# A change to a kernel

A Trainium2 kernel in raw Bass. Each change is traced through the code before it is run; then its result is given, and at the end why.

## The inputs

From the reference program:

~~~python
kernel_name = 'mk_adaln_attn_ffn_d1_seqx_r4_c9ca4f'
~~~

The reference program's inputs, by name, type and shape:

~~~text
x: float32 [4, 512, 512]
fside_BxSxS_0: float32 [4, 512, 512]
cond_512: float32 [4, 128]
L0_cond_w: float32 [512]
L0_cond_u: float32 [512]
L0_attn_ln1_g: float32 [512]
L0_attn_ln1_b: float32 [512]
L0_attn_ln2_g: float32 [512]
L0_attn_ln2_b: float32 [512]
L0_attn_tm_w: float32 [512]
L0_attn_tm_u: float32 [512]
L0_attn_tm_mu_r: float32 [512]
L0_attn_tm_mu_k: float32 [512]
L0_attn_tm_mu_v: float32 [512]
L0_attn_tm_Wr: float32 [512, 512]
L0_attn_tm_Wk: float32 [512, 512]
L0_attn_tm_Wv: float32 [512, 512]
L0_attn_tm_Wout: float32 [512, 512]
L0_attn_cm_mu_r: float32 [512]
L0_attn_cm_mu_k: float32 [512]
L0_attn_cm_Wr: float32 [512, 512]
L0_attn_cm_Wk: float32 [512, 512]
L0_attn_cm_Wv: float32 [512, 512]
L0_cond2_w: float32 [512]
L0_cond2_u: float32 [512]
L0_ffn_gate_w: float32 [32, 512]
L0_ffn_gate_bias: float32 [32]
L0_ffn_fc1_w: float32 [256, 512]
L0_ffn_fc2_w: float32 [512, 256]
L0_ffn_w1: float32 [32, 256, 256]
L0_ffn_w2: float32 [32, 256, 256]
L0_ffn_shared_up_w: float32 [1024, 512]
L0_ffn_shared_down_w: float32 [512, 1024]
~~~

## The kernel

This version passes the check below. Parts that the changes do not touch are left out, as marked.

~~~python
import math
from contextlib import ExitStack
import concourse.bass as bass
from concourse import mybir
F32 = mybir.dt.float32
ALU = mybir.AluOpType
ACT = mybir.ActivationFunctionType
AX = mybir.AxisListType
P = 128
VECTORS = ['cond_w', 'cond2_w', 'cond_u', 'cond2_u', 'tm_u', 'ln1_g', 'ln1_b', 'ln2_g', 'ln2_b',
           'mu_r', 'mu_k', 'mu_v', 'cm_mu_r', 'cm_mu_k']
SQUARES = ['Wr', 'Wk', 'Wv', 'Wout', 'cWr', 'cWk', 'cWv']
# ... lines 13 to 27 left out
def build(nc, A):
    B, C, T = A['xT'].shape
    K = C // P
    E = A['gateT'].shape[1]
    LAT = A['fc1T'].shape[1]
    KL = LAT // P
    INTER = A['w1T'].shape[2]
    KI = INTER // P
    SH = A['upT'].shape[1]
    KS = SH // P
    TT = T // P
    NT = B * TT
    G = 4
# ... lines 41 to 51 left out
    with ctx:
        limit = 212800 // 4
        arena = ctx.enter_context(nc.sbuf_tensor("arena", [P, limit], F32))
        psum = ctx.enter_context(nc.psum_tensor("banks", [P, 8, 512], F32))
        top = [0]
        def place(*dims):
# ... lines 58 to 65 left out
            return v.rearrange(f"p ({' '.join(names)}) -> p {' '.join(names)}",
                               **{c: d for c, d in zip(names, dims)})
# ... lines 68 to 83 left out
        MIXES = ['mu_r', 'mu_k', 'mu_v', 'cm_mu_r', 'cm_mu_k']
# ... lines 85 to 88 left out
        W = {n: place(K, C) for n in SQUARES}
        H = place(K, T)
        MR, MK, MV = (place(K, T) for _ in range(3))
        NR, NK = (place(K, T) for _ in range(2))
# ... lines 93 to 99 left out
        XF = place(K, T)
        RS, TMP = (place(T) for _ in range(2))
        decay, scratch32 = (TMP[:, n * 32:n * 32 + 2 * K * B].rearrange("p (w k b) -> p w k b", w=2, k=K) for n in range(2))
        def side(b, m):
            if isinstance(b, int) and b == B - 1:
# ... lines 105 to 107 left out
            return XA[:, m - 2] if isinstance(b, int) and b == B - 2 else NK[:, m - 2]
        def side_made(b, m):
            if isinstance(b, int) and b >= B - 2:
                return 8 * (B - 1) + K * (b - B + 2) + m + 1
            return 8 * (b + 1) + ORDER.index((1, m)) + 1
        def direct(b):
            return isinstance(b, int) and b >= B - 2
# ... lines 115 to 123 left out
        Q2 = place(2, T)
        ZROW = place(ROW)
        ZEROS, ZEROED = 20, 2 * RING
        RKV = ((0, 1, 2), (3, 4, 7))
        O_BANK = (0, 1, 3, 4)
        def mix_banks(b):
            if isinstance(b, int) and b == B - 1:
                return dict(k2=(3, 4, 0, 1), r2=(7, 2, 3, 4), v2=(0, 1, 7, 2))
            return dict(k2=(0, 1, 3, 4), r2=(2, 7, 0, 1), v2=(3, 4, 2, 7))
        def V(name, k):
            return vec[:, VECTORS.index(name), k:k + 1]
        DECAY = psum[:, 6, 0:2 * K * B].rearrange("p (w k b) -> p w k b", w=2, k=K)
        STAT = psum[:, 5, :]
        def dcol_of(table, it):
            return table[:, it['w'], it['k'], bass.ds(it['b'], 1)]
        def column(table, name, k):
            return table[:, MIXES.index(name), k:k + 1]
        def mixed(which):
            return (MIXES[:3], (MR, MK, MV)) if which == 1 else (MIXES[:2:-1], (NK, NR))
        def bank(n):
            return psum[:, n, :]
        S = {n: sem(n) for n in '''
            params_loaded ones_ready cond_summed cond_ready rest_ready log_exp columns_ready
            keys_clipped keys_exp bonus_exp ev_ready euv_ready fwd_done bwd_done den_ready num_ready inv_ready scaled_by_inv fin_done
            gates_ready
            k_loaded0 k_loaded1
            first_x_loaded xa_loaded sigx_ready y_tile
            z1_ready sq1_ready mean1_done var1_done rs1_ready norm1_ready own1_ready mix1_ready
            z2_ready sq2_ready mean2_done var2_done rs2_ready norm2_ready own2_ready mix2_ready mix_columns shifts_ready
            r_mm k_mm v_mm o_mm r2_mm k2_mm v2_mm
            r_evac k_evac v_evac o_evac r2_evac k2_evac k2_ready v2_evac
            xf_loaded x_summed
            xnew_ready xnew_sig xs_ready xs_stored0 xs_stored1
            dve_step act_step sp_settled
            up_loaded down_loaded down_step fg_loaded bias_loaded fg_mm logits_copied rows_copied sig_ready
            selected ranked routed ident_ready slots_zeroed sums_zeroed zero_ready scattered
            weighed up_mm up_relu up_ready down_mm down_evac w1_loaded w2_loaded
            xg_loaded0 xg_loaded1 xg_loaded2 xg_loaded3 meta_ready
# ... lines 162 to 164 left out
        w_loaded = {n: sem("loaded_" + n) for n in SQUARES}
# ... lines 166 to 168 left out
        def item(i, half, b, k, w, par):
            return dict(i=i, half=half, b=b, k=k, w=w, par=par, prev=None)
        first_items = [item(k, k // 2, 0, k, 0, k % 2) for k in range(K)]
        ORDER = [(1, 0)] + [(0, k) for k in range(K)] + [(1, k) for k in range(1, K)]
        def body_items(b):
            return [item(8 * b + j, 4 * b + j // 2, b - 1 if w else b + 1, k, w, j % 2)
                    for j, (w, k) in enumerate(ORDER)]
        second_items = [item(K + k, (K + k) // 2, 1, k, 0, k % 2) for k in range(K)]
        last_items = [item(8 * (B - 1) + j, 4 * (B - 1) + j // 2, B - 2 + j // K, j % K, 1, j % 2) for j in range(8)]
        def view(dram, b):
            return dram[b].rearrange("(k p) t -> p k t", p=P)
# ... lines 180 to 199 left out
        GS, GM, OFF = (place(NT, G) for _ in range(3))
# ... lines 201 to 243 left out
        after = top[0]
# ... lines 245 to 254 left out
        def ld(sp, dst, name):
            return sp.dma_start(dst, A[name].rearrange("(k p) d -> p k d", p=P))
        def pair(dram, i):
            return dram[bass.ds(2 * i, 2)].rearrange("c p d -> p c d")
        def xg_load(sp, i, q, h):
            if not (isinstance(i, int) and i < 4):
# ... lines 261 to 270 left out
        def part2_early_sp(sp, bs):
            if 0 in bs:
                sp.wait_ge(S['v_mm'], 4 * B)
                ld(sp, FG[:, :, 0:LAT], 'fc1T').then_inc(S['fg_loaded'], 16)
                ld(sp, FG[:, :, LAT:], 'gateT').then_inc(S['fg_loaded'], 16)
                sp.dma_start(BIAS, A['bias'].partition_broadcast(P)).then_inc(S['bias_loaded'], 16)
            for q in range(2):
                sp.wait_ge(S[f'xs_stored{q}'], stored(bs[-1]))
            for b in bs:
                sp.dma_start(XS[:, b], view(xs_dram, b)).then_inc(xs_in[b], 16)
        def part2_sp(sp):
            front_done(sp)
            sp.wait_ge(S['sums_zeroed'], 16 * ZEROED)
            down = A['downT'].rearrange("(k p) d -> p k d", p=P)
            sp.dma_start(DOWNW[:, 0:KS - 2], down[:, 0:KS - 2]).then_inc(S['down_loaded'], 16)
            sp.dma_start(DOWNT, down[:, KS - 2:]).then_inc(S['down_loaded'], 16)
            w1 = A['w1T'].rearrange("e (k p) i -> p e k i", p=P)
            w2 = A['w2T'].rearrange("e (k p) i -> p e k i", p=P)
# ... lines 289 to 329 left out
            for b in range(B):
                for m in range(K):
                    sp.wait_ge(S['out_ready'], 4 * b + m + 1)
                    sp.dma_start(view(A['out'], b)[:, m, :], XN[:, b, m]).then_inc(S['out_stored0'], 16)
# ... lines 334 to 424 left out
        def part2_pe(pe):
            def product(out, w, x, m, kt):
                for k in range(kt):
                    ins = pe.matmul(out, w[:, k, m * P:(m + 1) * P], x[k], start=(k == 0), stop=(k == kt - 1))
                return ins
            def up(n):
# ... lines 431 to 437 left out
                product(bank(n % 2), UPW, [XS[:, b, k] for k in range(K)], m, K).then_inc(S['up_mm'], 1)
# ... lines 439 to 472 left out
            def t1(i, q, h):
                pe.wait_ge(S[f'xg_loaded{q}'], 16 * h + 16)
                if not (isinstance(i, int) and i < 2):
# ... lines 476 to 481 left out
            def m1(i, q, h, e):
                pe.wait_ge(S['xT_copied'], i + 1)
                if not (isinstance(i, int) and i < 2):
# ... lines 485 to 491 left out
            def t2(i, q, h):
                pe.wait_ge(S['h_ready'], i + 1)
                if not (isinstance(i, int) and i < 2):
# ... lines 495 to 500 left out
            def m2(i, q, h, e):
                pe.wait_ge(S['hT_copied'], i + 1)
                if not (isinstance(i, int) and i < 2):
# ... lines 504 to 548 left out
            def fc2(b, between):
                pe.wait_ge(S['yT_ready'], KL * (b + 1))
                for m in range(K):
                    if b:
                        pe.wait_ge(S['out_ready'], 4 * (b - 1) + m + 1)
                    product(bank((7, 0, 1, 2)[m]), FC2, [YL[:, b % 2, k] for k in range(KL)], m, KL)\
                        .then_inc(S['fc2_mm'], 1)
                    if m == 2:
                        between()
# ... lines 558 to 562 left out
        def part2_act(act, step):
# ... lines 564 to 583 left out
            def relu(i, q, h):
                act.wait_ge(S['m1_mm'], i + 1)
                if not (isinstance(i, int) and i < 2):
# ... lines 587 to 589 left out
            def hT(i, q, h):
                act.wait_ge(S['t2_mm'], i + 1)
                if not (isinstance(i, int) and i < 2):
# ... lines 593 to 595 left out
            def result(i, q, h):
                act.wait_ge(S['m2_mm'], i + 1)
                if not (isinstance(i, int) and i < 4):
# ... lines 599 to 622 left out
        def part2_dve(dve, step):
# ... lines 624 to 646 left out
            own = GS.rearrange("p n (g o) -> p n g o", o=1).to_broadcast([P, NT, G, G])
            other = GS.rearrange("p n (o g) -> p n o g", o=1).to_broadcast([P, NT, G, G])
            dve.tensor_tensor(RK, other, own, ALU.is_gt)
            did(dve.tensor_tensor(RE, other, own, ALU.is_equal))
# ... lines 651 to 721 left out
            def xT(i, q, h):
                dve.wait_ge(S['t1_mm'], i + 1)
                if not (isinstance(i, int) and i < 2):
# ... lines 725 to 742 left out
            def four(h, last):
                for q in range(4):
                    if not (last and q > 1):
                        xT(4 * h + q + 2, (q + 2) % 4, h + (q + 2) // 4)
# ... lines 747 to 749 left out
            xT(0, 0, 0)
            meta(0, 0)
            xT(1, 1, 0)
# ... lines 753 to 794 left out
        def _(sp):
            for q in range(2):
                sp.sem_inc(S[f'xs_stored{q}'], 16)
            sp.dma_start(vec, A['vectors'].rearrange("p (v k) -> p v k", k=K)).then_inc(S['params_loaded'], 16)
            sp.dma_start(condT, A['condT']).then_inc(S['params_loaded'], 16)
            def settle():
                sp.sem_inc(S['sp_settled'], 1)
            def load_key(it):
                par = it['par']
                if not (isinstance(it['i'], int) and it['i'] < 2):
                    sp.wait_ge(S['euv_ready'], it['i'] - 1)
                settle()
                sp.dma_start(KV[:, par], view(A['fT'], it['b'])[:, it['k'], :]).then_inc(S[f'k_loaded{par}'], 16)
            def load_x(b):
                if not (isinstance(b, int) and b == 1):
                    sp.wait_ge(S['y_tile'], 4 * b)
                settle()
                sp.dma_start(XA, view(A['xT'], b)).then_inc(S['xa_loaded'], 16)
            def load_x_again(b):
                sp.dma_start(XF, view(A['xT'], b)).then_inc(S['xf_loaded'], 16)
            def store_xs(b, m):
                sp.wait_ge(S['xs_ready'], 4 * b + m + 1)
                settle()
                sp.dma_start(view(xs_dram, b)[:, m, :], side(b, m)).then_inc(S[f'xs_stored{m % 2}'], 16)
# ... lines 819 to 831 left out
            def iteration(b, prev, nxt, items, following):
                for n, it in enumerate(items):
                    nx = items[n + 1] if n + 1 < len(items) else following
                    if nx is not None:
                        load_key(nx)
                    if prev and n == 0:
                        load_x_again(b - 1)
                    if not prev and n == 0:
                        sp.wait_ge(S['zero_ready'], 2)
                    if nxt:
                        zero_slots(8 * b + n - 4 if prev else n)
                    else:
                        zero_sums(n // 2, n % 2)
                    if nxt and n == 1:
                        load_x(b + 1)
                if not nxt:
                    sp.wait_ge(S['x_summed'], K * (B - 1))
                    load_x_again(b)
# ... lines 850 to 865 stand in the diff
            iteration(B - 1, True, False, last_items, None)
            sp.wait_ge(S['r2_mm'], 4 * B)
            ld(sp, UPW, 'upT').then_inc(S['up_loaded'], 16)
            part2_sp(sp)
        @block.gpsimd
        def _(pool):
            def mid(it):
                i, par = it['i'], it['par']
                pool.wait_ge(S['keys_exp'], i + 1)
                pool.tensor_tensor(EV, EK, KV[:, par], ALU.mult).then_inc(S['ev_ready'], 1)
            def post(it):
                i, par = it['i'], it['par']
                pool.wait_ge(S['euv_ready'], i + 1)
                pool.tensor_tensor(F[:, par, 0], F[:, par, 0], EUV, ALU.add).then_inc(S['num_ready'], 1)
                pool.wait_ge(S['inv_ready'], i + 1)
                pool.tensor_tensor(F[:, par, 1], F[:, par, 1], INV, ALU.mult)
                pool.wait_ge(S['num_ready'], i + 1)
                pool.tensor_tensor(F[:, par, 0], F[:, par, 0], INV, ALU.mult).then_inc(S['scaled_by_inv'], 1)
            def gate_product(b, m):
                pool.wait_ge(S['k_evac'], 4 * b + m + 1)
# ... lines 886 to 892 stand in the diff
                    if adds and 3 <= n < 3 + K:
                        add_x(b - 1, n - 3)
                    for m in gates.get(n, ()):
                        gate_product(b, m)
                    if nx is not None:
                        mid(nx)
                    post(it)
                for m in gates.get(len(items), ()):
                    gate_product(b, m)
            def add_x(b, m):
                if m == 0:
                    pool.wait_ge(S['z2_ready'], b + 1)
                    pool.wait_ge(S['xf_loaded'], 16 * (b + 1))
                whole = XN[:, bass.ds(b, 1), m].rearrange("p o t -> p (o t)")
                pool.tensor_tensor(whole, whole, XF[:, m], ALU.add).then_inc(S['x_summed'], 1)
            pool.wait_ge(S['zero_ready'], 1)
            pool.iota(ZROW[:, AT_TOKEN:AT_TOKEN + 1], pattern=[[0, 1]], base=B * T, channel_multiplier=1,
                      allow_small_or_imprecise_dtypes=True).then_inc(S['zero_ready'], 1)
            mid(first_items[0])
            slots(first_items, second_items[0])
            slots(second_items, body_items(1)[0], 0, FIRST)
            with pool.Fori(1, B - 1) as b:
                slots(body_items(b), body_items(b + 1)[0], b, USUAL, True)
            slots(last_items, None, B - 1, USUAL, True)
# ... lines 917 to 920 left out
        def _(act):
# ... lines 922 to 934 left out
            def post(it):
                i, par = it['i'], it['par']
                act.wait_ge(S['den_ready'], i + 1)
                act.wait_ge(S['scaled_by_inv'], i)
                step.did(act.activation(INV, F[:, par, 1], ACT.Ln, scale=dcol_of(rest, it)))
                step.wait()
                act.activation(INV, INV, ACT.Exp, scale=-1.0, bias=dcol_of(log_rest, it)).then_inc(S['inv_ready'], 1)
            def slot(it, nx):
                if nx is not None:
                    pre(nx)
                post(it)
            def gates(b, m):
                act.wait_ge(S['gates_ready'], 4 * b + m)
                act.wait_ge(S['r_mm'], 4 * b + m + 1)
                act.activation(SRt, bank(RKV[m % 2][0]), ACT.Sigmoid).then_inc(S['r_evac'], 1)
                act.wait_ge(S['k_mm'], 4 * b + m + 1)
                act.activation(SKt, bank(RKV[m % 2][1]), ACT.Sigmoid, bias=tmu[:, m:m + 1]).then_inc(S['k_evac'], 1)
            def square(which, b):
                act.wait_ge(S[f'z{which}_ready'], b + 1)
                dst = MR if which == 1 else NR
                act.activation(dst, H, ACT.Square).then_inc(S[f'sq{which}_ready'], 1)
            def rsqrt(which, b):
                act.wait_ge(S[f'var{which}_done'], b + 1)
                if which == 2 and isinstance(b, int):
                    act.wait_ge(S['xs_ready'], 4 * min(b, B - 2))
                step.did(act.activation(RS, STAT, ACT.Ln, bias=eps_col))
                step.wait()
                act.activation(RS, RS, ACT.Exp, scale=-0.5).then_inc(S[f'rs{which}_ready'], 1)
            act.wait_ge(S['mix_columns'], len(MIXES))
            act.wait_ge(S['shifts_ready'], 1)
            def own(which, b):
                for n, (name, out) in enumerate(zip(*mixed(which))):
                    if name == 'mu_k' and not (isinstance(b, int) and b < 2):
                        act.wait_ge(S['v2_mm'], 4 * (b - 1))
                    if name == 'cm_mu_k' and not (isinstance(b, int) and b == 0):
                        for q in range(2):
                            act.wait_ge(S[f'xs_stored{q}'], stored(b - 1 if not isinstance(b, int) else min(b - 1, B - 3)))
                    for k in range(K):
                        if n == 0 and k % 2 == 0:
                            act.wait_ge(S[f'norm{which}_ready'], 2 * b + k // 2 + 1)
                        act.activation(out[:, k], H[:, k], ACT.Identity, scale=column(MUG, name, k),
                                       bias=shift_b[:, which - 1, k:k + 1]).then_inc(S[f'own{which}_ready'], 1)
            def sig_first_x():
                act.wait_ge(S['first_x_loaded'], 16)
                for k in range(K):
                    ins = act.activation(XF[:, k], XF[:, k], ACT.Sigmoid)
                    ins.then_inc(S['sigx_ready'], 1)
            def sig_x(b):
                act.wait_ge(S['xa_loaded'], 16 * b)
                for k in range(K):
                    act.activation(XA[:, k], XA[:, k], ACT.Sigmoid).then_inc(S['sigx_ready'], 1)
            def receptance2(b, m):
                act.wait_ge(S['r2_mm'], 4 * b + m + 1)
                act.activation(R2S[:, m], bank(mix_banks(b)['r2'][m]), ACT.Sigmoid).then_inc(S['r2_evac'], 1)
            def key2(b, m):
                act.wait_ge(S['k2_mm'], 4 * b + m + 1)
                act.activation(K2S[:, m], bank(mix_banks(b)['k2'][m]), ACT.Relu).then_inc(S['k2_evac'], 1)
# ... lines 992 to 1000 left out
            def front(b):
                square(1, b)
                rsqrt(1, b)
                own(1, b)
            def ln_exp():
                act.preload_act_table_set("natural_log_exp_and_others")
            def iteration(b, nxt):
                items = body_items(b) if nxt else last_items
                nexts = items[1:] + [body_items(b + 1)[0] if nxt else None]
                gates(b, 0)
                square(2, b - 1)
                ln_exp()
                slot(items[0], nexts[0])
                rsqrt(2, b - 1)
                gates(b, 1)
                ln_exp()
                own(2, b - 1)
                slot(items[1], nexts[1])
                gates(b, 2)
                gates(b, 3)
                if nxt:
                    sig_x(b + 1)
                ln_exp()
                slot(items[2], nexts[2])
                key2(b - 1, 0)
                key2(b - 1, 1)
                slot(items[3], nexts[3])
                key2(b - 1, 2)
                key2(b - 1, 3)
                slot(items[4], nexts[4])
                for m in range(K):
                    receptance2(b - 1, m)
                ln_exp()
                slot(items[5], nexts[5])
                if nxt:
                    square(1, b + 1)
                slot(items[6], nexts[6])
                if nxt:
                    rsqrt(1, b + 1)
                slot(items[7], nexts[7])
                if nxt:
                    own(1, b + 1)
                else:
                    square(2, b)
                sig_new(b - 1)
            ln_exp()
            act.wait_ge(S['rest_ready'], 1)
            step.did(act.activation(log_rest, rest, ACT.Ln))
            step.wait()
# ... lines 1050 to 1073 stand in the diff
                step.rebase(base + one * (b - 1))
                iteration(b, True)
                assert step.n == one, step.n
            step.rebase(base + one * (B - 2))
            iteration(B - 1, False)
            rsqrt(2, B - 1)
            logits(act, range(0, 6))
            own(2, B - 1)
            logits(act, range(6, AHEAD))
            for m in range(K):
                key2(B - 1, m)
            for m in range(K):
                receptance2(B - 1, m)
            sig_new(B - 1)
            logits(act, range(AHEAD, EARLY))
            part2_act(act, step)
        @block.vector
        def _(dve):
# ... lines 1092 to 1148 left out
            def fwd(it):
                i, par = it['i'], it['par']
                dve.wait_ge(S['keys_exp'], i + 1)
                if not (isinstance(i, int) and i < 2):
# ... lines 1153 to 1174 left out
            def bonus_num(it):
                i, par = it['i'], it['par']
                if not (isinstance(i, int) and i < 1):
# ... lines 1178 to 1180 left out
            def fin(it):
                i, k, par = it['i'], it['k'], it['par']
                dve.wait_ge(S['scaled_by_inv'], i + 1)
                last = isinstance(it['b'], int)
                if it['w'] and not last:
                    dve.wait_ge(S[f'xs_stored{k % 2}'], stored(it['b'] - 1))
                    if k >= 2:
                        dve.wait_ge(S['k2_mm'], 4 * it['b'] + 4)
                if it['w'] and last:
                    if it['b'] == B - 2 and k < 2:
                        dve.wait_ge(S[f'xs_stored{k % 2}'], stored(B - 3))
                    if it['b'] == B - 1 and k == 2:
                        dve.wait_ge(S['gates_ready'], 4 * B)
                dst = side(it['b'], k) if it['w'] else xn(it['b'], k)
                dve.scalar_tensor_tensor(dst, F[:, par, 1], 2.0, F[:, par, 0], ALU.subtract, ALU.mult)\
                   .then_inc(S['fin_done'], 1)
            def slot(it, between=lambda: None):
                fwd(it)
                if it['next'] is not None:
                    clip(it['next'])
                dve.wait_ge(S['fwd_done'], it['i'] + 1)
                back(it, 1).then_inc(S['bwd_done'], 1)
                if it['prev'] is not None:
                    fin(it['prev'])
                between()
                back(it, 0)
                bonus_den(it)
                bonus_num(it)
            def product(b, m):
                dve.wait_ge(S['gates_ready'], 4 * b + m + 1)
                dve.wait_ge(S['v_mm'], 4 * b + m + 1)
                dve.tensor_tensor(PROD[:, m], PROD[:, m], bank(RKV[m % 2][2]), ALU.mult).then_inc(S['v_evac'], 1)
            def y_stage(b, ks=range(K)):
                for k in ks:
                    dve.wait_ge(S['sigx_ready'], 4 * b + k + 1)
                    if k == 0:
                        dve.wait_ge(S['fin_done'], K * (b + 1) if isinstance(b, int) and b < 2 else 8 * b - 3)
                    sig = XF[:, k] if isinstance(b, int) and b == 0 else XA[:, k]
                    ins = dve.scalar_tensor_tensor(xn(b, k), sig, out_scale[:, bass.ds(b, 1)], xn(b, k),
                                                   ALU.mult, ALU.mult)
                    ins.then_inc(S['y_tile'], 1)
            def residual(b, m):
                dve.wait_ge(S['o_mm'], 4 * b + m + 1)
                dve.tensor_tensor(xn(b, m), xn(b, m), bank(O_BANK[m]), ALU.add).then_inc(S['o_evac'], 1)
            def center(which, b):
                dve.wait_ge(S[f'mean{which}_done'], b + 1)
                mean = psum[:, 5:6, :].to_broadcast([P, K, T])
                dve.tensor_tensor(H, xn_all(b), mean, ALU.subtract).then_inc(S[f'z{which}_ready'], 1)
            def normalise(which, b):
                dve.wait_ge(S[f'rs{which}_ready'], b + 1)
# ... lines 1231 to 1238 left out
                for k in range(0, K, half):
                    dve.tensor_tensor(H[:, k:k + half], H[:, k:k + half], rs, ALU.mult)\
                       .then_inc(S[f'norm{which}_ready'], 1)
            def mixes(which, b, between=lambda n: None):
                names, outs = mixed(which)
                for n, (name, out) in enumerate(zip(names, outs)):
                    for k in range(K):
                        dve.wait_ge(S[f'own{which}_ready'], K * len(names) * b + K * n + k + 1)
                        ins = dve.scalar_tensor_tensor(out[:, k, 1:T], H[:, k, 0:T - 1], column(RESTG, name, k),
                                                       out[:, k, 1:T], ALU.mult, ALU.add)
                    first = FIRSTB[:, MIXES.index(name)].rearrange("p (k o) -> p k o", o=1)
                    ins = dve.tensor_tensor(out[:, :, 0:1], out[:, :, 0:1], first, ALU.add)
                    ins.then_inc(S[f'mix{which}_ready'], 1)
                    between(n)
            def final_a(b, m):
                dve.wait_ge(S['v2_mm'], 4 * b + m + 1)
                dve.wait_ge(S['r2_evac'], 4 * b + m + 1)
                dve.tensor_tensor(R2S[:, m], R2S[:, m], bank(mix_banks(b)['v2'][m]), ALU.mult).then_inc(S['v2_evac'], 1)
# ... lines 1257 to 1271 left out
            def chain(items, following):
                for n, it in enumerate(items):
                    it['prev'] = items[n - 1] if n else None
                    it['next'] = items[n + 1] if n + 1 < len(items) else following
                return items
            def iteration(b, nxt):
                items = chain(body_items(b) if nxt else last_items, body_items(b + 1)[0] if nxt else None)
                slot(items[0])
                product(b, 0)
                normalise(2, b - 1)
                slot(items[1])
                product(b, 1)
                mixes(2, b - 1)
                product(b, 2)
                product(b, 3)
                slot(items[2])
                slot(items[3])
                slot(items[4])
                if nxt:
                    slot(items[5], lambda: y_stage(b + 1))
                    center(1, b + 1)
                else:
                    slot(items[5])
                slot(items[6])
                final_a(b - 1, 0)
                final_a(b - 1, 1)
                slot(items[7])
                if nxt:
                    normalise(1, b + 1)
                fin(items[7])
                final_a(b - 1, 2)
                final_a(b - 1, 3)
                for m in range(K):
                    residual(b, m)
                if nxt:
                    mixes(1, b + 1)
                    dve.wait_ge(S['mix1_ready'], 3 * b + 6)
                center(2, b)
# ... lines 1310 to 1339 stand in the diff
            with dve.Fori(1, B - 1) as b:
                step.rebase(base + one * (b - 1))
                iteration(b, True)
                assert step.n == one, (step.n, one)
            step.rebase(base + one * (B - 2))
            iteration(B - 1, False)
            normalise(2, B - 1)
            rows(dve, range(0, 6))
            mixes(2, B - 1, between=lambda n: rows(dve, range(6 + 3 * n, min(9 + 3 * n, AHEAD))))
            for m in range(K):
                final_a(B - 1, m)
            x_new_all(B - 1)
            x_sides(B - 1)
            part2_dve(dve, step)
        @block.tensor
        def _(pe):
            def product(out, w, x, m, kt, done):
                for k in range(kt):
                    ins = pe.matmul(out, w[:, k, m * P:(m + 1) * P], x[:, k], start=(k == 0), stop=(k == kt - 1))
                ins.then_inc(done, 1)
            pe.wait_ge(S['ones_ready'], 1)
            pe.wait_ge(S['params_loaded'], 32)
            pe.matmul(bank(7)[:, 0:B], ones, condT, start=True, stop=True).then_inc(S['cond_summed'], 1)
            pe.wait_ge(S['ones_ready'], 2)
            def xn(b):
                return XN[:, bass.ds(b, 1)].rearrange("p o k t -> p (o k) t")
            def mean(which, b):
                src = xn(b)
                if not isinstance(b, int):
                    pe.wait_ge(S['y_tile' if which == 1 else 'o_evac'], 4 * b + 4)
                for k in range(K):
                    if isinstance(b, int):
                        pe.wait_ge(S['y_tile' if which == 1 else 'o_evac'], 4 * b + k + 1)
                    ins = pe.matmul(STAT, ones, src[:, k], start=(k == 0), stop=(k == K - 1))
                ins.then_inc(S[f'mean{which}_done'], 1)
            def var(which, b):
                src = MR if which == 1 else NR
                pe.wait_ge(S[f'sq{which}_ready'], b + 1)
                for k in range(K):
                    ins = pe.matmul(STAT, ones, src[:, k], start=(k == 0), stop=(k == K - 1))
                ins.then_inc(S[f'var{which}_done'], 1)
            def rkv(b, m, between=lambda: None):
                later = not (isinstance(b, int) and b == 0)
                for n, (name, src, done, evac) in enumerate((('Wr', MR, 'r_mm', 'r_evac'), ('Wk', MK, 'k_mm', 'k_evac'),
                                                             ('Wv', MV, 'v_mm', 'v_evac'))):
                    if isinstance(b, int) and b == 0 and m == 0:
                        pe.wait_ge(w_loaded[name], 16)
                    if m == 0:
                        pe.wait_ge(S['mix1_ready'], 3 * b + n + 1)
                    if later or m > 1:
                        pe.wait_ge(S[evac], 4 * b + m - 1)
                    product(bank(RKV[m % 2][n]), W[name], src, m, K, S[done])
                    if n == 0:
                        between()
            def o_proj(b, between=lambda: None):
                pe.wait_ge(S['v_evac'], 4 * b + 4)
                if isinstance(b, int) and b == 0:
                    pe.wait_ge(w_loaded['Wout'], 16)
                for m in range(K):
                    if not (isinstance(b, int) and b == 0):
                        if m < 2:
                            pe.wait_ge(S['r2_evac'], 4 * b - 1 + m)
                        else:
                            pe.wait_ge(S['v2_evac'], 4 * b - 5 + m)
                    product(bank(O_BANK[m]), W['Wout'], PROD, m, K, S['o_mm'])
                    if m == 1:
                        between()
            def k2(b):
                last = isinstance(b, int) and b == B - 1
                pe.wait_ge(S['mix2_ready'], 2 * b + 1)
                if isinstance(b, int) and b == 0:
                    for n in ('cWr', 'cWk', 'cWv'):
                        pe.wait_ge(w_loaded[n], 16)
                for m in range(K):
                    if last and m < 3:
                        pe.wait_ge(S['rows_copied'], AHEAD - 2 + m)
                        pe.wait_ge(S['logits_copied'], AHEAD - 2 + m)
                    if not last:
                        pe.wait_ge(S['k_evac'], 4 * b + (7 if m < 2 else 8))
                    product(bank(mix_banks(b)['k2'][m]), W['cWk'], NK, m, K, S['k2_mm'])
            def r2(b):
                pe.wait_ge(S['mix2_ready'], 2 * b + 2)
                for m in range(K):
                    if m >= 2:
                        pe.wait_ge(S['k2_evac'], 4 * b + m - 1)
                    elif not (isinstance(b, int) and b == B - 1):
                        pe.wait_ge(S['v_evac'], 4 * b + 7 + m)
                    product(bank(mix_banks(b)['r2'][m]), W['cWr'], NR, m, K, S['r2_mm'])
            def v2(b, m):
                if m == 0:
                    pe.wait_ge(S['k2_ready'], 2 * b + 2)
# ... lines 1431 to 1454 stand in the diff
                    o_proj(b)
# ... lines 1456 to 1465 stand in the diff
            k2(B - 1)
            r2(B - 1)
            for m in range(K):
                v2(B - 1, m)
            part2_pe(pe)
def kernel(**inputs):
    import numpy as np
    import concourse.bacc as bacc
    from concourse.bass_utils import run_bass_kernel_spmd
    f = {n: np.asarray(v) for n, v in inputs.items()}
    cols = lambda name: f[name].reshape(-1, P).T
    names = ['L0_cond_w', 'L0_cond2_w', 'L0_cond_u', 'L0_cond2_u', 'L0_attn_tm_u', 'L0_attn_ln1_g', 'L0_attn_ln1_b',
             'L0_attn_ln2_g', 'L0_attn_ln2_b', 'L0_attn_tm_mu_r', 'L0_attn_tm_mu_k', 'L0_attn_tm_mu_v',
             'L0_attn_cm_mu_r', 'L0_attn_cm_mu_k']
    arrays = {
        'xT': f['x'].transpose(0, 2, 1), 'fT': f['fside_BxSxS_0'].transpose(0, 2, 1), 'condT': f['cond_512'].T,
        'vectors': np.concatenate([cols(n) for n in names], axis=1),
        'Wr': f['L0_attn_tm_Wr'].T, 'Wk': f['L0_attn_tm_Wk'].T, 'Wv': f['L0_attn_tm_Wv'].T,
# ... lines 1484 to 1497 left out
~~~

## The check

Each version is built for the chip and then run in the instruction-level simulator with its race detector on. The run must end, and the outputs must be finite and agree with the reference within bounds. A version can fail by a data race, a semaphore race, a deadlock, NaN or inf, wrong values, a read of memory that it has not written, or a refusal by the build. The simulator fills memory that was never written with NaN and refuses most reads of bytes that still belong to an earlier tile.

## Change 1, to the kernel above

~~~diff
--- before.py
+++ after.py
@@ -850,16 +850,19 @@
                     part2_early_sp(sp, range(B - 2))
                 if prev and nxt:
                     final(b - 1)
+            def load_square(n):
+                sp.dma_start(W[n], A[n].rearrange("(k p) d -> p k d", p=P)).then_inc(w_loaded[n], 16)
             for it in first_items[:2]:
                 load_key(it)
-            for n in SQUARES[:3]:
-                sp.dma_start(W[n], A[n].rearrange("(k p) d -> p k d", p=P)).then_inc(w_loaded[n], 16)
-            for it in first_items[2:]:
-                load_key(it)
+            sp.dma_start(XF, view(A['xT'], 0)).then_inc(S['first_x_loaded'], 16)
+            load_square('Wr')
+            load_key(first_items[2])
+            load_square('Wk')
+            load_key(first_items[3])
+            load_square('Wv')
             load_key(second_items[0])
-            sp.dma_start(XF, view(A['xT'], 0)).then_inc(S['first_x_loaded'], 16)
             for n in SQUARES[3:]:
-                sp.dma_start(W[n], A[n].rearrange("(k p) d -> p k d", p=P)).then_inc(w_loaded[n], 16)
+                load_square(n)
             iteration(0, False, True, second_items, body_items(1)[0])
             with sp.Fori(1, B - 1) as b:
                 iteration(b, True, True, body_items(b), body_items(b + 1)[0])
@@ -886,7 +889,7 @@
                 if m == 0 and not (isinstance(b, int) and b == 0):
                     pool.wait_ge(S['o_mm'], 4 * b)
                 pool.tensor_tensor(PROD[:, m], SRt, SKt, ALU.mult).then_inc(S['gates_ready'], 1)
-            FIRST, USUAL = {1: (0,), 3: (1,), 4: (2, 3)}, {0: (0,), 1: (1,), 2: (2, 3)}
+            FIRST, USUAL = {2: (0,), 3: (1,), 4: (2, 3)}, {0: (0,), 1: (1,), 2: (2, 3)}
             def slots(items, following, b=None, gates={}, adds=False):
                 for n, it in enumerate(items):
                     nx = items[n + 1] if n + 1 < len(items) else following
@@ -1050,24 +1053,28 @@
             act.activation(bonus_b, log_rest, ACT.Exp, scale=-1.0).then_inc(S['log_exp'], 1)
             act.wait_ge(S['columns_ready'], 1)
             pre(first_items[0])
-            for it, nx in zip(first_items, first_items[1:] + [second_items[0]]):
+            for it, nx in zip(first_items[:3], first_items[1:]):
                 slot(it, nx)
-                if it['k'] == K - 1:
-                    sig_first_x()
-                    ln_exp()
-            front(0)
-            items = second_items + [body_items(1)[0]]
-            for n in range(K):
-                if n in (1, 3):
-                    gates(0, n // 2)
-                    ln_exp()
-                slot(items[n], items[n + 1])
+            sig_first_x()
+            ln_exp()
+            slot(first_items[3], second_items[0])
+            slot(second_items[0], second_items[1])
+            square(1, 0)
+            slot(second_items[1], second_items[2])
+            rsqrt(1, 0)
+            own(1, 0)
+            gates(0, 0)
+            ln_exp()
+            slot(second_items[2], second_items[3])
+            gates(0, 1)
+            sig_x(1)
+            ln_exp()
+            slot(second_items[3], body_items(1)[0])
             gates(0, 2)
-            gates(0, 3)
-            sig_x(1)
             ln_exp()
             square(1, 1)
             rsqrt(1, 1)
+            gates(0, 3)
             own(1, 1)
             base, one = step.n, 8 + 2
             with act.Fori(1, B - 1) as b:
@@ -1310,30 +1317,29 @@
                 x_new_all(b - 1)
                 x_sides(b - 1)
             chain(first_items, second_items[0])
+            items = chain(second_items, body_items(1)[0])
+            items[0]['prev'] = first_items[-1]
             clip(first_items[0])
             for it in first_items:
                 slot(it)
-            fin(first_items[-1])
-            y_stage(0)
+            slot(items[0], lambda: y_stage(0))
             center(1, 0)
+            slot(items[1])
             normalise(1, 0)
             mixes(1, 0)
-            items = chain(second_items, body_items(1)[0])
-            slot(items[0])
+            slot(items[2])
             product(0, 0)
-            slot(items[1])
-            slot(items[2])
+            slot(items[3])
             product(0, 1)
-            slot(items[3])
             fin(items[3])
+            y_stage(1)
             product(0, 2)
-            product(0, 3)
-            y_stage(1)
             center(1, 1)
             normalise(1, 1)
-            for m in range(K):
-                residual(0, m)
-            mixes(1, 1)
+            product(0, 3)
+            mixes(1, 1, between=lambda n: residual(0, n) if n < 2 else None)
+            residual(0, 2)
+            residual(0, 3)
             dve.wait_ge(S['mix1_ready'], 6)
             center(2, 0)
             base, one = step.n, 8 * 2 + 2 * 3
@@ -1431,24 +1437,19 @@
                 if m >= 2:
                     pe.wait_ge(S['r2_evac'], 4 * b + m - 1)
                 product(bank(mix_banks(b)['v2'][m]), W['cWv'], K2S, m, K, S['v2_mm'])
-            def iteration(b, prev, nxt):
+            def iteration(b, nxt):
                 rkv(b, 0)
-                if prev:
-                    rkv(b, 1, lambda: var(2, b - 1))
-                else:
-                    rkv(b, 1)
+                rkv(b, 1, lambda: var(2, b - 1))
                 rkv(b, 2)
                 rkv(b, 3)
-                if prev:
-                    k2(b - 1)
-                    r2(b - 1)
-                    v2(b - 1, 0)
-                    v2(b - 1, 1)
+                k2(b - 1)
+                r2(b - 1)
+                v2(b - 1, 0)
+                v2(b - 1, 1)
                 if nxt:
                     mean(1, b + 1)
-                if prev:
-                    v2(b - 1, 2)
-                    v2(b - 1, 3)
+                v2(b - 1, 2)
+                v2(b - 1, 3)
                 if nxt:
                     o_proj(b, lambda: var(1, b + 1))
                 else:
@@ -1456,10 +1457,15 @@
                 mean(2, b)
             mean(1, 0)
             var(1, 0)
-            iteration(0, False, True)
+            for m in range(3):
+                rkv(0, m)
+            mean(1, 1)
+            rkv(0, 3, lambda: var(1, 1))
+            o_proj(0)
+            mean(2, 0)
             with pe.Fori(1, B - 1) as b:
-                iteration(b, True, True)
-            iteration(B - 1, True, False)
+                iteration(b, True)
+            iteration(B - 1, False)
             fg_tiles(pe, range(0, 3))
             var(2, B - 1)
             fg_tiles(pe, range(3, AHEAD))
~~~

### Trace

1. Inventory, in diff order.
 - SP: XF load moves before `Wr`; weights and keys interleave; `load_square` does the same DMA and increment on `w_loaded[n]`.
 - Pool: `FIRST` moves gate product (0,0) from n=1 to n=2 (PROD, `gates_ready`).
 - ACT: `sig_first_x` before slot first[3]; `square(1,0)`, `rsqrt(1,0)`, `own(1,0)` among the second slots; gates(0,0) shifts; `sig_x(1)` moves before slot(second[3]); gates(0,3) lands after `square(1,1)` and `rsqrt(1,1)` (MR, RS, STAT, `r_evac`, `k_evac`).
 - DVE: `y_stage(0)` inside slot(items[0]); `center(1,0)`, `normalise`, `mixes` earlier; product(0,3) after `normalise(1,1)`; residuals 0 and 1 inside `mixes(1,1)`.
 - PE: `iteration` loses `prev`; the prologue becomes rkv(0,0..2), `mean(1,1)`, rkv(0,3) with `var(1,1)` after its r product, `o_proj(0)`, `mean(2,0)`.

2. SP. Can the early loads block? The XF load and `load_square` carry no waits. The third and fourth keys have i=2 and i=3, waiting `euv_ready` 1 and 2. `Wr` is issued ahead of key 2, and slots 0 and 1 need only the first two keys. The keys each keep their own parity semaphore. No cycle.

3. Do the moved slots on DVE, ACT and Pool form a cycle? K=4. DVE slot(items[0]) clips items[1], then runs `fin(first[3])`, raising `fin_done` to 4, then `y_stage(0)`, which waits `sigx_ready` 1..4 and `fin_done` 4. ACT issued `sig_first_x` before slot(first[3]), so these arrive. ACT slot(second[0]) needs the clip of second[1], done before `between`, and its `den_ready`, which comes after. ACT `square(1,0)` waits `z1_ready` 1 from `center(1,0)`; `mean(1,0)` waits `y_tile` 1..4. No cycle.

4. Next trips. DVE slot(items[1]) precedes `normalise(1,0)`; ACT slot(second[1]) precedes `rsqrt(1,0)`: they agree. Then ACT `own(1,0)` feeds DVE `mixes(1,0)`, PE rkv(0,0), and ACT gates(0,0). Pool at n=2 runs `gate_product(0,0)`, waiting `k_evac` 1, before mid(second[3]), whose `pre` ACT issues after gates(0,0). Pool's post(items[1]) came earlier, so DVE `fin(items[1])` in slot(items[2]) is served. At n=3 Pool waits `k_evac` 2, from gates(0,1), issued before ACT slot(second[3]). Closed.

5. PE evacuation waits. rkv(0,2) waits each evac at 1; `v_evac` 1 comes from product(0,0). rkv(0,3) waits 2; product(0,1) supplies `v_evac` 2. `mean(1,1)` waits `y_tile` 5..8 from `y_stage(1)`, which precedes product(0,2) and needs `sigx_ready` 8 from `sig_x(1)`, issued before ACT slot(second[3]), and `fin_done` 8 from `fin(items[3])`. No hang here.

6. `var(1,1)` sits between the r and k products of rkv(0,3), waiting `sq1_ready` 2. `square(1,1)` waits `z1_ready` 2, from `center(1,1)`, which waits `mean1_done` 2 and follows product(0,2). product(0,2) waits `gates_ready` 3, and Pool's product waits `k_evac` 3 from gates(0,2), which ACT issues before `square(1,1)`. gates(0,3) then waits `k_mm` 4, issued after `var(1,1)`; it comes after `rsqrt(1,1)`. No cycle. STAT is written by `var(1,1)` after `center(1,1)` has read it, through `sq1_ready`.

7. MR. `square` has `dst = MR if which == 1 else NR`, then `act.activation(dst, H, ACT.Square)`, with only `act.wait_ge(S['z1_ready'], 2)`. The r product of rkv(0,3) reads all four blocks of MR: `product(bank(RKV[m % 2][n]), W[name], src, m, K, S[done])` with src = MR and m = 3. Is that read finished before the square overwrites MR?

8. What does `z1_ready` 2 carry? `center(1,1)` waits `mean1_done` 2, raised by the last matmul of `mean(1,1)`. PE issues it before rkv(0,3). The Trainium skill's PSUM page says matmuls start and complete in program order, so it covers rkv(0,2), not the later r product. That product raises `r_mm` to 4.

9. Does another wait give `r_mm` 4 to ACT? gates(0,2) waits `r_mm` 3 and `k_mm` 3. gates(0,3), which waits `r_mm` 4, is now after the square. DVE before `center(1,1)` has waited only `v_mm` 3 and `gates_ready` 3; Pool's products up to m=2 rest on `k_evac` 3. The r product itself waits `r_evac` 2, which does not bind it before the square. The old order put `mean(1,1)` after rkv(0,3) and gates(0,3) before the square; both covers are gone. The PE read of MR and the ACT write of MR are unordered. PE may well win in time, since the centre takes longer, but no semaphore states it.

10. MV. `own(1,1)` writes MR, MK, MV. Its printed waits are `norm1_ready` 3 and 4; the `mu_k` wait is skipped because b < 2. gates(0,3) supplies `r_mm` 4 and `k_mm` 4, so MR and MK are covered. MV needs the v product of rkv(0,3), `v_mm` 4. Only DVE product(0,3) waits for that, and it now follows `normalise(1,1)`, so the `norm1_ready` values do not carry it. The v product follows the k product on PE and waits `v_evac` 2. The ACT write of MV is a second unordered pair.

11. Remaining places. `o_proj(0)` waits `v_evac` 4, which through product(0,3) covers `gates_ready` 4 and the gate reads of banks 0, 1, 3 and 4. Residuals 0 and 1 inside `mixes(1,1)` wait `o_mm` 1 and 2, which need product(0,3), issued earlier. `mean(2,0)` waits `o_evac` 1..4, all issued. `step.n` bases are taken after the prologue as before. No space is added.

12. Weighing. Waits are satisfiable and there is no cycle. Two write-after-read pairs, MR in `square(1,1)` and MV in `own(1,1)`, have lost every ordering path, on every schedule. Values might survive by timing, yet the race detector should report MR first. The forecast is a data race.

Verdict before the run: it fails with a data race (chance of passing: 6 in 100).

### Result

The version failed with a data race.

~~~text
RaceCondition: Single-core race (core 0)
WRITE(arena) without proper synchronization with prior op READ(arena) which is PE instruction #50, but this WRITE is only synchronized with PE instructions through #49.
Prior Instruction I-5361 :  PE Matmult wait:S[r_evac]>=2 out=[dt.float32@banks_set+1536:[[4096, 128], [1, 512]]] in=[dt.float32@arena_set+25016:[[53200, 128], [1, 512]], dt.float32@arena_set+9016:[[53200, 128], [1, 128]]] start_tensor_calc=True stop_tensor_calc=False tile_size=(128, 128) tile_position=(0, 0) 
Current Instruction I-2180 : ACT Activation wait:S[z1_ready]>=2 out=[dt.float32@arena_set+25016:[[53200, 128], [1, 2048]]] in=[dt.float32@arena_set+22968:[[53200, 128], [1, 2048]], 0, 1, 0] func=ActivationFunctionType.Square  update:S[sq1_ready]++1
~~~

## Trying a fix

Steps 7 to 9 found this fault: PE #50, I-5361, is the first r matmul of rkv(0,3), and ACT I-2180, `square(1,1)`, has cover only through #49. This repair gives ACT `r_mm` 4 before the square and, for step 10's MV pair, `v_mm` 4 before `own(1,1)`.

~~~diff
--- before.py
+++ after.py
@@ -1073,7 +1073,9 @@
             gates(0, 2)
             ln_exp()
+            act.wait_ge(S['r_mm'], 4)
             square(1, 1)
             rsqrt(1, 1)
             gates(0, 3)
+            act.wait_ge(S['v_mm'], 4)
             own(1, 1)
             base, one = step.n, 8 + 2
~~~

The r product precedes `var(1,1)` on PE and needs only `mean(1,1)` and `r_evac` 2, so waiting for `r_mm` 4 closes no cycle. The v product needs `v_evac` 2 from product(0,1), issued long before. Both waits cover all four blocks, and the next increments of either count follow `mix1_ready` 4 or later, thus after the waits. The risk is a further pair in the moved prologue, perhaps in left-out lines, which the first race hid. Chance of passing: 87 in 100.

The patched version passed the check.

The run confirms that both waits can be met and that, beyond the MR and MV pairs, the first race hid no further fault that the check finds; the patched version was not run on a chip. The patch cures the fault and keeps the change's order. The forecast leaves out that the v product also stands behind `var(1,1)`, which needs the square; the `v_mm` wait comes after it. Given up is the overlap of the square with the r product, and of `own(1,1)`'s MR and MK writes with the v product; a wait at `mu_v` in `own` would spare the latter. No run tested the `v_mm` wait alone.

## Why change 1 failed

The rule, in the Trainium skill's overview, is that engines are ordered only through semaphores. Before the change, `mean(1, 1)` followed `rkv(0, 3)` on PE, and `gates(0, 3)` stood before the square on ACT, so each covered the read of MR. `product(0, 3)` before `center(1, 1)` covered MR and MV. A chip has the same hazard. Whether the square would really overtake the matmuls depends on timing (not run).

The trace in hindsight. The forecast was right. Steps 7 to 9 decided it, and they hold. Step 1 says that `center(1,0)`, `normalise` and `mixes` move earlier on DVE. In the diff they move later: they stood before `slot(items[0])`, and now the centre follows that slot while `normalise(1, 0)` and `mixes(1, 0)` follow `slot(items[1])`. Step 4 uses the right order, so the verdict does not rest on this. Step 2 has a harmless false phrase, "slots 0 and 1 need only the first two keys": in slot 1 Pool runs `mid(nx)` for `first_items[2]`, which reads the third key. That load waits only `euv_ready` 1, so no cycle follows. Step 10's MV pair is not in the message. The printed waits bear it out, and the patched version adds `act.wait_ge(S['v_mm'], 4)` for it, so it no longer has that fault. The detector reported MR first, as step 12 expected.

To carry over. When a reduction is moved ahead of matmuls on PE, recount which matmuls its semaphore still covers, and check each later write on another engine to the buffers that the overtaken matmuls read. Do the same when a wait that covered such a read, as in `gates(0, 3)` or `product(0, 3)`, is moved behind the write or behind the signal that the write rests on.
